# Transformer block: causal linear attention, GELU feed-forward, ternary feed-forward

A Trainium2 kernel in raw Bass, and a series of changes to it. Each change is traced through the code, then its result is given.

Each group of 512 tokens passes through layer norm, causal attention with an ELU-plus-one feature map, a GELU feed-forward and a second feed-forward with ternary weights. Every engine runs its own straight list of calls: `first()` covers the weight preparation, most of the first group and the start of the next, and `step(g)` interleaves the stages of neighbouring groups. Several products that need full precision are computed by `split3` from a high and a low part; for activations, the scalar engine copies the high part out of PSUM and the vector engine subtracts it to get the low part. Eight one-bank PSUM tensors (`bank_f`, `bank_y`, `bank_a`, `bank_p`, `bank_q`) are reused many times. Named semaphores, many with counts derived from call indices such as `g`, `h` and `t`, order the writes and reads across engines.

## The inputs

The reference program's inputs, by name, type and shape:

~~~text
L0_attn_x: float32 [8, 512, 256]
L0_attn_ln1_w: float32 [256]
L0_attn_ln1_b: float32 [256]
L0_attn_q_w: float32 [64, 256]
L0_attn_q_b: float32 [64]
L0_attn_k_w: float32 [64, 256]
L0_attn_k_b: float32 [64]
L0_attn_v_w: float32 [256, 256]
L0_attn_v_b: float32 [256]
L0_attn_o_w: float32 [256, 256]
L0_attn_o_b: float32 [256]
L0_attn_ln2_w: float32 [256]
L0_attn_ln2_b: float32 [256]
L0_attn_f1_w: float32 [1024, 256]
L0_attn_f1_b: float32 [1024]
L0_attn_f2_w: float32 [256, 1024]
L0_attn_f2_b: float32 [256]
L0_ffn_W_fc: float32 [1024, 256]
L0_ffn_ln_w: float32 [1024]
L0_ffn_ln_b: float32 [1024]
L0_ffn_W_proj: float32 [256, 1024]
~~~

## The kernel

This version passes the check below. Parts that the changes do not touch are left out, as marked.

~~~python
from contextlib import ExitStack
import concourse.bass as bass
from concourse import mybir
F32 = mybir.dt.float32
F32R = mybir.dt.float32r
ALU = mybir.AluOpType
ACT = mybir.ActivationFunctionType
AXX = mybir.AxisListType.X
P = 128
LN_EPS = 1e-5
ATTN_EPS = 1e-6
ABSMEAN_EPS = 1e-6
RH = 8
RG = 3
def build(nc, x, wqk_d, wv_d, wo_d, f1_d, f2_d, fc_d, pj_d, vec_d, rows_d, out):
    G, N, D = x.shape
    FQ = 64
    T = N // P
    KD = D // P
    H = f1_d.shape[2]
    KH = H // P
    VW = D + 2
    NV = vec_d.shape[1]
    assert (T, KD, KH, NV) == (4, 2, 8, 35)
    def tiles(dram, g, h):
        return dram[g].rearrange("(t p) d -> p t d", p=P)[:, 2 * h:2 * h + 2, :]
    with ExitStack() as ctx:
        def sb(name, shape, dt=F32):
            return ctx.enter_context(nc.sbuf_tensor(name, shape, dt))
        def sem(name):
            return ctx.enter_context(nc.semaphore(name))
        bank = {n: ctx.enter_context(nc.psum_tensor("bank_" + n, [P, 512], F32))
                for n in ("f0", "f1", "y0", "y1", "p", "a0", "a1", "a2")}
        bank_f, bank_y, bank_a = [[bank[c + n] for n in "01"] for c in "fya"]
        bank_p, bank_q = bank["p"], bank["a2"]
        def by_k(b):
            return b[:].rearrange("p (k n) -> p k n", k=KD)
        wqk = [sb("wqk_hi", [P, KD, P], F32R), sb("wqk_lo", [P, KD, P], F32R)]
        wvo = [sb("wvo_hi", [P, KD, D], F32R), sb("wvo_lo", [P, KD, D], F32R)]
        wf1 = [sb("wf1_hi", [P, KD, H], F32R), sb("wf1_lo", [P, KD, H], F32R)]
        wf2 = sb("wf2", [P, KH, D])
        wfc = sb("wfc_t", [P, KD, H], F32R)
        wpj = sb("wpj_t", [P, KH, D], F32R)
        ident = sb("ident", [P, P])
        mean_w = sb("mean_w", [P, P])
        mask = sb("mask", [P, P])
        neg_half = sb("neg_half", [P, 8])
        fence = sb("fence", [P, 1])
        vec = sb("vec", [P, NV])
        ln1w_c, ln1b_c, ln2w_c, ln2b_c, vb_c = [vec[:, 2 * n:2 * n + 2] for n in range(5)]
        qkb_c, f1b_c, ln3w_c, ln3b_c = vec[:, 10:11], vec[:, 11:19], vec[:, 19:27], vec[:, 27:35]
        qk_bias = sb("qk_bias", [P, 1])
        f1_bias = sb("f1_bias", [P, KH])
# ... lines 54 to 117 left out
        def _(sp):
# ... lines 119 to 136 left out
            sp.dma_start(fc_raw, fc_d).then_inc(s["fc_loaded"], 16)
            sp.wait_ge(s["wf1_lo"], 4)
            sp.wait_ge(s["f1b_done"], 1)
            sp.dma_start(pj_raw, pj_d).then_inc(s["pj_loaded"], 16)
# ... lines 141 to 149 left out
        def _(pe):
            def split3(ps, w, r, start, stop, skip=False):
                pe.matmul(ps, w[0], r[0], start=start, stop=False, skip_group_check=skip)
                pe.matmul(ps, w[0], r[1], start=False, stop=False, skip_group_check=skip)
                return pe.matmul(ps, w[1], r[0], start=False, stop=stop, skip_group_check=skip)
            def flip(b, src, h):
# ... lines 156 to 159 left out
                return mm
            def qkb():
                pe.wait_ge(s["wqk_loaded"], 16)
                pe.wait_ge(s["vec_loaded"], 16)
                for k in range(KD):
                    mm = pe.matmul(bank_f[0][:, 0:1], wqk_raw[:, k, :], ln1b_c[:, k:k + 1],
                                   start=(k == 0), stop=(k == KD - 1))
                mm.then_inc(s["qkb_done"], 1)
            def wvo_mm():
                pe.wait_ge(s["wv_loaded"], 16)
                pe.wait_ge(s["wo_loaded"], 16)
                for c in range(KD):
                    for k in range(KD):
                        mm = pe.matmul(bank_y[1][:, c * D:(c + 1) * D], wv_raw[:, k, c * P:(c + 1) * P],
                                       wo_raw[:, k, :], start=(k == 0), stop=(k == KD - 1))
                mm.then_inc(s["wvo_done"], 1)
            def bvo():
                pe.wait_ge(s["wide_ready"], 4)
                pe.wait_ge(s["wvo_copied"], 1)
                for n, rhs in enumerate((wo_raw[:, 0, :], wo_raw[:, 1, :], wvo_raw[:, 0, :], wvo_raw[:, 1, :])):
                    mm = pe.matmul(bank_p[:, 0:D], wide[:, n, :], rhs, start=(n == 0), stop=(n == 3))
                mm.then_inc(s["bvo_done"], 1)
            def f1b():
                pe.wait_ge(s["f1_loaded"], 16)
                pe.wait_ge(s["vec_loaded"], 16)
                for m in range(KH):
                    for k in range(KD):
                        mm = pe.matmul(bank_y[0][:, m:m + 1], f1_raw[:, k, m * P:(m + 1) * P], ln2b_c[:, k:k + 1],
                                       start=(k == 0), stop=(k == KD - 1))
                mm.then_inc(s["f1b_done"], 1)
            def theta_sum():
                pe.wait_ge(s["abs_summed"], 4)
                pe.wait_ge(s["wvo_lo"], 2)
                pe.wait_ge(s["sums_w"], 2)
                pe.matmul(bank_y[1][:, 0:4], mean_w[:], abs_sum[:], start=True, stop=True).then_inc(s["theta_sum"], 1)
            def cpj():
                pe.wait_ge(s["tern"], 4)
                pe.wait_ge(s["ln3_hi"], 2)
                pe.wait_ge(s["ln3_lo"], 2)
                pe.wait_ge(s["bo_ready"], 1)
                pe.wait_ge(s["eps_raw_ready"], 1)
                for k in range(KH):
                    mm = pe.matmul(bank_p[0:4, 0:D], ln3_split[:, k, :], wpj[:, k, :],
                                   start=(k == 0), stop=(k == KH - 1))
                mm.then_inc(s["cpj_done"], 1)
            def spread():
                pe.wait_ge(s["rows_ready"], 1)
                pe.wait_ge(s["select_ready"], 3)
                for r in range(2):
                    mm = pe.matmul(bank_p[:, r * D:(r + 1) * D], row_select[:, r, :], pj_rows,
                                   start=True, stop=True)
                mm.then_inc(s["spread_done"], 1)
            def tu(g, h):
                pe.wait_ge(s["u_ready"], 4 * g + 2 * h + 2)
                if g:
                    pe.wait_ge(s["z2_lo"], 2 * (g - 1) + h + 1)
                else:
                    pe.wait_ge(s["consts"], 2)
                flip(bank_a[h], u, h).then_inc(s["tu_done"], 1)
            def qk_mm(g):
                pe.wait_ge(s["u_lo"], 2 * g + 2)
                if g:
                    pe.wait_ge(s["xa_ready"], 4 * (g - 1) + 4)
                else:
                    pe.wait_ge(s["wqk_lo"], 2)
                for k in range(KD):
                    mm = split3(bank_q[:], [w[:, k, :] for w in wqk], [r[:, k, :] for r in uT],
                                k == 0, k == KD - 1)
                mm.then_inc(s["qk_done"], 1)
            def scores(g):
                pe.wait_ge(s["qk_lo"], 2 * g + 2)
                def block_of(ps, j, q0, q1):
                    pe.matmul(ps, k_stack[:, j * P:(j + 1) * P], q_stack[:, q0:q1], start=True, stop=False)
                    return pe.matmul(ps, k_lo[:, j * P:(j + 1) * P], q_stack[0:FQ, q0:q1], start=False, stop=True)
                for j in range(T):
                    mm = block_of(bank_q[:, j * P:(j + 1) * P], j, j * P, (j + 1) * P)
                mm.then_inc(s["s_done"], 1)
                block_of(bank_a[0][:, 0:3 * P], 0, P, N)
                block_of(bank_a[0][:, 3 * P:N], 2, 3 * P, N).then_inc(s["s_done"], 1)
                block_of(bank_a[1][:, 0:2 * P], 1, 2 * P, N).then_inc(s["s_done"], 1)
            def v_mm(g, h):
                pe.wait_ge(s["ae_lo" if h == 0 else "af_lo"], g + 1)
                if g == 0:
                    pe.wait_ge(s["wvo_lo"], 2)
                for j in range(2):
                    t = 2 * h + j
                    for k in range(KD):
                        mm = split3(bank_a[h][:, j * D:(j + 1) * D], [r[:, k, t * P:(t + 1) * P] for r in uT],
                                    [w[:, k, :] for w in wvo], k == 0, k == KD - 1)
                mm.then_inc(s["v_done"], 1)
            def attend(g, t):
                pe.wait_ge(s["v_lo"], 2 * g + t // 2 + 1)
                if t == 0:
                    pe.wait_ge(s["ad_lo"], g + 1)
                    if g == 0:
                        pe.wait_ge(s["eps_ready"], 1)
                        pe.wait_ge(s["rows_w"], 7)
                if t == 3:
                    pe.wait_ge(s["xa_ready"], 4 * g + 1)
                b = (bank_q, bank_a[0], bank_a[1], bank_q)[t]
                pe.matmul(b[:, 0:VW], ones_row[:], eps_row[:], start=True, stop=False)
                for j in range(t + 1):
                    if j == t:
                        w = [a[:, t * P:(t + 1) * P] for a in ad]
                    elif j == 1:
                        w = [a[:, (t - 2) * P:(t - 1) * P] for a in af]
                    else:
                        c = t - 1 if j == 0 else 3
                        w = [a[:, c * P:(c + 1) * P] for a in ae]
                    mm = split3(b[:, 0:VW], w, [r[:, j, :] for r in v], False, j == t)
                mm.then_inc(s["av_done"], 1)
            def tz2(g, h):
                pe.wait_ge(s["z2_ready"], 4 * g + 2 * h + 2)
                pe.wait_ge(s["xa_ready"], 4 * g + h + 2)
                flip(bank_a[h], z, h).then_inc(s["tz2_done"], 1)
            def f1(g, m):
                if m == 0:
                    pe.wait_ge(s["z2_lo"], 2 * g + 2)
                    if g == 0:
                        pe.wait_ge(s["wf1_lo"], 4)
                        pe.wait_ge(s["qk_bias_ready"], 1)
                if m >= 2:
                    pe.wait_ge(s["h_ready"], 8 * g + m - 1)
                elif g:
                    pe.wait_ge(s["h3_ready"], 8 * (g - 1) + m + 7)
                for k in range(KD):
                    mm = split3(bank_f[m % 2][:], [w[:, k, m * P:(m + 1) * P] for w in wf1],
                                [r[:, k, :] for r in z2T], k == 0, k == KD - 1)
                mm.then_inc(s["f1_done"], 1)
            def f2(g, k):
                if k == 0:
                    if g:
                        pe.wait_ge(s["g_lo"], 16 * (g - 1) + 16)
                    else:
                        pe.wait_ge(s["f2_loaded"], 16)
                        pe.wait_ge(s["f1_bias_ready"], 1)
                        pe.wait_ge(s["theta_ready"], 1)
                pe.wait_ge(s["h_ready"], 8 * g + k + 1)
                for t in range(T):
                    mm = pe.matmul(bank_y[t // 2][:, (t % 2) * D:(t % 2 + 1) * D],
                                   hring[:, (8 * g + k) % RH, t * P:(t + 1) * P], wf2[:, k, :],
                                   start=(k == 0 and t % 2 == 0), stop=(k == KH - 1), skip_group_check=True)
                mm.then_inc(s["f2_done"], 1)
            def tz3(g, h):
                pe.wait_ge(s["z3_ready"], 4 * g + 2 * h + 2)
                pe.wait_ge(s["h_ready"], 8 * g + 7 + h)
                flip(bank_f[h], z, h).then_inc(s["tz3_done"], 1)
            def fc(g, t, c):
                pe.wait_ge(s["z3_lo"], 2 * g + max(t // 2, c if t == 0 else 0) + 1)
                if t:
                    pe.wait_ge(s["h3_ready"], 8 * g + 2 * (t - 1) + c + 1)
# ... lines 311 to 331 left out
                if q == 0:
                    if g or h:
                        pe.wait_ge(s["out_ready"], 4 * g + 2 * h)
                    else:
                        pe.wait_ge(s["spread_ready"], 1)
                for i in range(2):
                    m = 2 * q + i
                    for t in range(2):
                        for part in range(2):
                            mm = pe.matmul(bank_p[:, t * D:(t + 1) * D],
                                           gr[part][:, (8 * g + 4 * h + q) % RG, i, t * P:(t + 1) * P], wpj[:, m, :],
                                           start=(m == 0 and t == 0 and part == 0), stop=(m == KH - 1 and part == 1),
                                           skip_group_check=True)
                mm.then_inc(s["pj_done"], 1)
            def first():
                qkb(); wvo_mm(); tu(0, 0); tu(0, 1); qk_mm(0); bvo(); f1b(); scores(0); v_mm(0, 0); v_mm(0, 1)
                attend(0, 0); attend(0, 1); attend(0, 2); attend(0, 3); tz2(0, 0); theta_sum(); tz2(0, 1); f1(0, 0)
                f1(0, 1); f1(0, 2); f1(0, 3); f2(0, 0); f2(0, 1); f2(0, 2); tu(1, 0); tu(1, 1); f1(0, 4); cpj()
                qk_mm(1); f2(0, 3); f1(0, 5); spread(); f1(0, 6); f2(0, 4); f2(0, 5); f1(0, 7); scores(1); f2(0, 6)
                f2(0, 7); v_mm(1, 0); v_mm(1, 1); attend(1, 0); attend(1, 1); tz3(0, 0); attend(1, 2); fc(0, 0, 0)
                tz3(0, 1); attend(1, 3); fc(0, 0, 1); fc(0, 1, 0); fc(0, 1, 1); tr(0, 0, 0); fc(0, 2, 0)
                tr(0, 0, 1); fc(0, 2, 1); tr(0, 0, 2); fc(0, 3, 0); proj(0, 0, 0); tr(0, 0, 3); tz2(1, 0)
                fc(0, 3, 1); proj(0, 0, 1); tz2(1, 1); tr(0, 1, 0); proj(0, 0, 2); proj(0, 0, 3)
            def step(g):
                f1(g, 0); tu(g + 1, 0); tr(g - 1, 1, 1); f1(g, 1); f1(g, 2); f1(g, 3); tr(g - 1, 1, 2)
                tr(g - 1, 1, 3); proj(g - 1, 1, 0); f1(g, 4); tu(g + 1, 1); f1(g, 5); f1(g, 6); qk_mm(g + 1)
                f2(g, 0); f2(g, 1); f2(g, 2); f2(g, 3); f2(g, 4); f2(g, 5); scores(g + 1); f1(g, 7); f2(g, 6)
                f2(g, 7); v_mm(g + 1, 0); v_mm(g + 1, 1); proj(g - 1, 1, 1); proj(g - 1, 1, 2); proj(g - 1, 1, 3)
                attend(g + 1, 0); tz3(g, 0); attend(g + 1, 1); tz3(g, 1); attend(g + 1, 2); fc(g, 0, 0); fc(g, 0, 1)
                fc(g, 1, 0); fc(g, 1, 1); attend(g + 1, 3); tr(g, 0, 0); fc(g, 2, 0); tr(g, 0, 1); fc(g, 2, 1)
                tr(g, 0, 2); proj(g, 0, 0); tr(g, 0, 3); tz2(g + 1, 0); fc(g, 3, 0); proj(g, 0, 1); fc(g, 3, 1)
# ... lines 363 to 383 left out
        def _(act):
            def wqk_hi():
                act.wait_ge(s["wqk_loaded"], 16)
                act.wait_ge(s["vec_loaded"], 16)
                for k in range(KD):
                    act.activation(wqk[0][:, k, :], wqk_raw[:, k, :], ACT.Copy,
                                   scale=ln1w_c[:, k:k + 1]).then_inc(s["wqk_hi"], 1)
            def wvo_hi():
                act.wait_ge(s["wvo_done"], 1)
                act.wait_ge(s["vec_loaded"], 16)
                act.activation(wvo_raw.rearrange("p k d -> p (k d)"), bank_y[1][:], ACT.Copy).then_inc(s["wvo_copied"], 1)
                for k in range(KD):
                    act.activation(wvo[0][:, k, :], bank_y[1][:, k * D:(k + 1) * D], ACT.Copy,
                                   scale=ln1w_c[:, k:k + 1]).then_inc(s["wvo_hi"], 1)
            def eps_split():
                act.wait_ge(s["eps_raw_ready"], 1)
                act.wait_ge(s["rows_w"], 7)
                act.activation(eps_row[0:1, :], eps_raw[0:1, :], ACT.Copy).then_inc(s["eps_hi_ready"], 1)
                act.activation(eps_hi[32:33, :], eps_raw[32:33, :], ACT.Copy).then_inc(s["eps_hi_ready"], 1)
            def wf1_hi(n):
                k, half = n // 2, n % 2
                act.wait_ge(s["f1_loaded"], 16)
                act.wait_ge(s["vec_loaded"], 16)
                cols = slice(half * 512, (half + 1) * 512)
                act.activation(wf1[0][:, k, cols], f1_raw[:, k, cols], ACT.Copy,
                               scale=ln2w_c[:, k:k + 1]).then_inc(s["wf1_hi"], 1)
            def abs_part(n):
                raw = (fc_raw, pj_raw)[n // 2][:, n % 2, :]
                act.wait_ge(s[("fc_loaded", "pj_loaded")[n // 2]], 16)
                if n:
                    act.wait_ge(s["abs_summed"], n)
                act.activation(scratch, raw, ACT.Abs, accum_out=abs_sum[:, n:n + 1]).then_inc(s["abs_summed"], 1)
            def ln3_hi():
                act.wait_ge(s["vec_loaded"], 16)
                act.activation(ln3_split[:, :, 0], ln3w_c, ACT.Copy).then_inc(s["ln3_hi"], 1)
                act.activation(ln3_split[:, :, 1], ln3b_c, ACT.Copy).then_inc(s["ln3_hi"], 1)
            def rows():
                act.wait_ge(s["cpj_done"], 1)
                act.activation(pj_rows, bank_p[0:4, 0:D], ACT.Copy).then_inc(s["rows_ready"], 1)
            def spread_copy():
                act.wait_ge(s["spread_done"], 1)
                act.activation(pj_rows_b[:].rearrange("p r d -> p (r d)"), bank_p[:], ACT.Copy).then_inc(s["spread_ready"], 1)
            def normalise(dst, src, n, t, row, ready):
                bias, scale = [a[n][:, row, t:t + 1] if n == 0 else a[n][:, t:t + 1] for a in (sh, rs)]
                act.activation(dst[:, t, :], src[:, t, :], ACT.Identity, bias=bias, scale=scale).then_inc(s[ready], 1)
            def u_norm(g, h):
                act.wait_ge(s["ln1_sh"], 2 * g + 1)
                if g:
                    act.wait_ge(s["tu_done"], 2 * (g - 1) + h + 1)
                for t in (2 * h, 2 * h + 1):
                    normalise(u, x_sb, 0, t, 1, "u_ready")
            def n1(g):
                act.wait_ge(s["ln1_sh"], 2 * g + 2)
                if g:
                    act.wait_ge(s["z2_ready"], 4 * g)
                    act.wait_ge(s["xs_ready"], 2 * g)
                for t in range(T):
                    normalise(xa, x_sb, 0, t, 0, "n1_ready")
            def u_hi(g, h):
                act.wait_ge(s["tu_done"], 2 * g + h + 1)
                if g:
                    act.wait_ge(s["v_done"], 2 * (g - 1) + h + 1)
                act.activation(uT[0][:, :, 2 * h * P:(2 * h + 2) * P], by_k(bank_a[h]), ACT.Copy).then_inc(s["u_hi"], 1)
            def qk_exp(g):
                act.wait_ge(s["qk_relu_ready"], g + 1)
                act.activation(bank_q[:], bank_q[:], ACT.Exp, bias=qk_bias[:]).then_inc(s["qk_exp_ready"], 1)
            def qk_hi(g):
                act.wait_ge(s["qk_ready"], g + 1)
                if g:
                    act.wait_ge(s["s_done"], 3 * g)
                act.activation(q_stack[0:FQ, :], bank_q[0:FQ, :], ACT.Copy).then_inc(s["qk_hi"], 1)
                act.activation(k_stack[FQ:P, :], bank_q[FQ:P, :], ACT.Copy).then_inc(s["qk_hi"], 1)
                act.activation(k_stack[0:FQ, :], bank_q[FQ:P, :], ACT.Copy).then_inc(s["qk_hi"], 1)
            def ad_hi(g):
                act.wait_ge(s["ad_masked"], g + 1)
                if g:
                    act.wait_ge(s["av_done"], 4 * g)
                act.activation(ad[0][:], bank_q[:], ACT.Copy).then_inc(s["ad_hi"], 1)
            def ae_hi(g):
                act.wait_ge(s["s_done"], 3 * g + 2)
                if g:
                    act.wait_ge(s["av_done"], 4 * g)
                act.activation(ae[0][:], bank_a[0][:], ACT.Copy).then_inc(s["ae_hi"], 1)
            def af_hi(g):
                act.wait_ge(s["s_done"], 3 * g + 3)
                if g:
                    act.wait_ge(s["av_done"], 4 * g)
                act.activation(af[0][:], bank_a[1][:, 0:2 * P], ACT.Copy).then_inc(s["af_hi"], 1)
            def v_hi(g, h):
                act.wait_ge(s["v_done"], 2 * g + h + 1)
                if g:
                    act.wait_ge(s["av_done"], 4 * g)
                act.activation(v[0][:, 2 * h:2 * h + 2, 0:D], by_k(bank_a[h]), ACT.Copy).then_inc(s["v_hi"], 1)
            def z2_norm(g, h):
                act.wait_ge(s["ln2_sh"], 2 * g + h + 1)
                if g:
                    act.wait_ge(s["tz3_done"], 2 * (g - 1) + h + 1)
                for t in (2 * h, 2 * h + 1):
                    normalise(z, xa, 1, t, 0, "z2_ready")
            def z2_hi(g, h):
                act.wait_ge(s["tz2_done"], 2 * g + h + 1)
                if g:
                    act.wait_ge(s["f1_done"], 8 * g)
                act.activation(z2T[0][:, :, 2 * h * P:(2 * h + 2) * P], by_k(bank_a[h]), ACT.Copy).then_inc(s["z2_hi"], 1)
            def gelu(g, m):
                act.wait_ge(s["f1_done"], 8 * g + m + 1)
                if 8 * g + m >= RH:
                    act.wait_ge(s["f2_done"], 8 * g + m - RH + 1)
                elif m == 0:
                    act.wait_ge(s["f1_bias_ready"], 1)
                elif m == 5:
                    act.wait_ge(s["spread_done"], 1)
                act.activation(hring[:, (8 * g + m) % RH, :], bank_f[m % 2][:], ACT.Gelu,
                               bias=f1_bias[:, m:m + 1]).then_inc(s["h_ready"], 1)
# ... lines 498 to 502 left out
            def z3_hi(g, h):
                act.wait_ge(s["tz3_done"], 2 * g + h + 1)
                if g:
                    act.wait_ge(s["fc_done"], 8 * (g - 1) + 4 * h + 4)
                act.activation(z3T[0][:, :, 2 * h * P:(2 * h + 2) * P], by_k(bank_f[h]), ACT.Copy).then_inc(s["z3_hi"], 1)
            def gelu3(g, t, c):
                act.wait_ge(s["fc_done"], 8 * g + 2 * t + c + 1)
                if g:
                    act.wait_ge(s["ln4_bn"], 8 * (g - 1) + 2 * t + c + 1)
                    act.wait_ge(s["tr_done"], 8 * (g - 1) + 4 * (t // 2) + 2 * c + 2)
                elif t == 0 and c == 0:
                    act.wait_ge(s["tern"], 4)
                act.activation(h3[:, t, c * 512:(c + 1) * 512], bank_f[c][:], ACT.Gelu).then_inc(s["h3_ready"], 1)
            def g_hi(g, h, q):
                n = 8 * g + 4 * h + q
                act.wait_ge(s["tr_done"], n + 1)
                if n >= RG:
                    act.wait_ge(s["pj_done"], n - RG + 1)
                for i in range(2):
                    m = 2 * q + i
                    act.activation(gr[0][:, n % RG, i, :], bank_y[q % 2][:, i * D:(i + 1) * D], ACT.Copy,
                                   scale=ln3w_c[:, m:m + 1]).then_inc(s["g_hi"], 1)
            def first():
                ln3_hi(); wqk_hi(); u_norm(0, 0); u_norm(0, 1); u_hi(0, 0); u_hi(0, 1); wvo_hi(); qk_exp(0)
                wf1_hi(0); qk_hi(0); wf1_hi(1); n1(0); ae_hi(0); af_hi(0); wf1_hi(2); wf1_hi(3); ad_hi(0)
                v_hi(0, 0); eps_split(); v_hi(0, 1); abs_part(0); abs_part(1); abs_part(2); abs_part(3)
                z2_norm(0, 0); z2_norm(0, 1); z2_hi(0, 0); z2_hi(0, 1); gelu(0, 0); gelu(0, 1); gelu(0, 2)
                u_norm(1, 0); gelu(0, 3); u_norm(1, 1); u_hi(1, 0); u_hi(1, 1); gelu(0, 4); rows(); n1(1); qk_exp(1)
                gelu(0, 5); qk_hi(1); spread_copy(); gelu(0, 6); gelu(0, 7); ae_hi(1); ad_hi(1); af_hi(1)
                v_hi(1, 0); v_hi(1, 1); z3_norm(0, 0); z3_hi(0, 0); z3_norm(0, 1); z3_hi(0, 1); gelu3(0, 0, 0)
                gelu3(0, 0, 1); gelu3(0, 1, 0); gelu3(0, 1, 1); g_hi(0, 0, 0); gelu3(0, 2, 0); g_hi(0, 0, 1)
                gelu3(0, 2, 1); z2_norm(1, 0); g_hi(0, 0, 2); gelu3(0, 3, 0); z2_norm(1, 1); z2_hi(1, 0)
                g_hi(0, 0, 3); z2_hi(1, 1); g_hi(0, 1, 0); u_norm(2, 0); gelu3(0, 3, 1)
            def step(g):
                u_norm(g + 1, 1); gelu(g, 0); gelu(g, 1); g_hi(g - 1, 1, 1); gelu(g, 2); g_hi(g - 1, 1, 2)
                gelu(g, 3); g_hi(g - 1, 1, 3); u_hi(g + 1, 0); gelu(g, 4); u_hi(g + 1, 1); qk_exp(g + 1); gelu(g, 5)
                qk_hi(g + 1); n1(g + 1); gelu(g, 6); ad_hi(g + 1); gelu(g, 7); af_hi(g + 1); ae_hi(g + 1)
                v_hi(g + 1, 0); v_hi(g + 1, 1); z3_norm(g, 0); z3_norm(g, 1); z3_hi(g, 0); z3_hi(g, 1)
                gelu3(g, 0, 0); gelu3(g, 0, 1); gelu3(g, 1, 0); gelu3(g, 1, 1); g_hi(g, 0, 0); gelu3(g, 2, 0)
                g_hi(g, 0, 1); z2_norm(g + 1, 0); gelu3(g, 2, 1); g_hi(g, 0, 2); z2_hi(g + 1, 0); z2_norm(g + 1, 1)
                gelu3(g, 3, 0); g_hi(g, 0, 3); gelu3(g, 3, 1); z2_hi(g + 1, 1); u_norm(g + 2, 0); g_hi(g, 1, 0)
# ... lines 544 to 560 left out
        def _(dve):
            def consts():
                dve.memset(neg_half[:], -0.5).then_inc(s["sums_w"], 1)
                dve.memset(mean_w[:], 1.0 / H).then_inc(s["sums_w"], 1)
                dve.memset(v[0][:, :, D:D + 1].bitcast(F32), 1.0).then_inc(s["rows_w"], 1)
                dve.memset(v[0][:, :, D + 1:VW].bitcast(F32), 0.0).then_inc(s["rows_w"], 1)
                dve.memset(v[1][:, :, D:VW].bitcast(F32), 0.0).then_inc(s["rows_w"], 1)
                dve.memset(ones_row[:].bitcast(F32), 1.0).then_inc(s["rows_w"], 1)
                dve.memset(eps_row[:].bitcast(F32), 0.0).then_inc(s["rows_w"], 1)
                dve.memset(eps_raw[:, D:D + 1], ATTN_EPS).then_inc(s["rows_w"], 1)
                dve.memset(eps_raw[:, D + 1:VW], 0.0).then_inc(s["rows_w"], 1)
            def wqk_lo():
                for k in range(KD):
                    dve.wait_ge(s["wqk_hi"], k + 1)
                    dve.scalar_tensor_tensor(wqk[1][:, k, :], wqk_raw[:, k, :], ln1w_c[:, k:k + 1],
                                             wqk[0][:, k, :].bitcast(F32), ALU.mult, ALU.subtract).then_inc(s["wqk_lo"], 1)
            def qk_bias_add():
                dve.wait_ge(s["qkb_done"], 1)
                dve.wait_ge(s["vec_loaded"], 16)
                dve.tensor_tensor(qk_bias[:], bank_f[0][:, 0:1], qkb_c, ALU.add).then_inc(s["qk_bias_ready"], 1)
            def wide_cols():
                dve.wait_ge(s["vec_loaded"], 16)
                dve.wait_ge(s["sums_w"], 2)
                for n, col in enumerate((vb_c[:, 0:1], vb_c[:, 1:2], ln1b_c[:, 0:1], ln1b_c[:, 1:2])):
                    dve.tensor_scalar(wide[:, n, :], mean_w[:], 0.0, col, ALU.mult, ALU.add).then_inc(s["wide_ready"], 1)
            def wvo_lo():
                dve.wait_ge(s["wvo_hi"], 2)
                for k in range(KD):
                    dve.scalar_tensor_tensor(wvo[1][:, k, :], bank_y[1][:, k * D:(k + 1) * D], ln1w_c[:, k:k + 1],
                                             wvo[0][:, k, :].bitcast(F32), ALU.mult, ALU.subtract).then_inc(s["wvo_lo"], 1)
            def bo_rows():
                dve.wait_ge(s["bvo_done"], 1)
                dve.tensor_scalar(eps_raw[:, 0:D], bank_p[0:33, 0:D], -ATTN_EPS, None, ALU.mult).then_inc(s["eps_raw_ready"], 1)
                dve.wait_ge(s["rows_loaded"], 16)
                dve.tensor_tensor(bo_b[:], bank_p[:, 0:D], ob_b, ALU.add).then_inc(s["bo_ready"], 1)
            def eps_lo():
                dve.wait_ge(s["eps_hi_ready"], 2)
                dve.tensor_tensor(eps_row[32:33, :], eps_raw[32:33, :], eps_hi[32:33, :].bitcast(F32),
                                  ALU.subtract).then_inc(s["eps_ready"], 1)
            def wf1_lo(n):
                k, half = n // 2, n % 2
                cols = slice(half * 512, (half + 1) * 512)
                dve.wait_ge(s["wf1_hi"], n + 1)
                dve.scalar_tensor_tensor(wf1[1][:, k, cols], f1_raw[:, k, cols], ln2w_c[:, k:k + 1],
                                         wf1[0][:, k, cols].bitcast(F32), ALU.mult, ALU.subtract).then_inc(s["wf1_lo"], 1)
            def f1_bias_add():
                dve.wait_ge(s["f1b_done"], 1)
                dve.tensor_tensor(f1_bias[:], bank_y[0][:, 0:KH], f1b_c, ALU.add).then_inc(s["f1_bias_ready"], 1)
            def threshold():
                dve.wait_ge(s["theta_sum"], 1)
                dve.tensor_reduce(abs_tot[:], bank_y[1][:, 0:4].rearrange("p (w n) -> p w n", w=2),
                                  AXX, ALU.add).then_inc(s["theta_ready"], 1)
                dve.wait_ge(s["theta_ready"], 1)
                dve.tensor_scalar(theta[:, 0:2], abs_tot[:], 0.5 * H / (H * D), 0.5 * ABSMEAN_EPS,
                                  ALU.mult, ALU.add).then_inc(s["theta_ready"], 1)
                dve.wait_ge(s["theta_ready"], 2)
                dve.tensor_scalar(theta[:, 2:4], theta[:, 0:2], -1.0, None, ALU.mult).then_inc(s["theta_ready"], 1)
            def ternary(n):
                w, k = n // 2, n % 2
                raw = (fc_raw, pj_raw)[w][:, k, :]
                dst = wfc[:, k, :] if w == 0 else wpj[:, 4 * k:4 * k + 4, :].rearrange("p m d -> p (m d)")
                dve.wait_ge(s["theta_ready"], 3)
                if n:
                    dve.wait_ge(s["tern"], n)
                dve.tensor_scalar(scratch, raw, theta[:, 2 + w:3 + w], None, ALU.is_lt).then_inc(s["low"], 1)
                dve.wait_ge(s["low"], n + 1)
                dve.scalar_tensor_tensor(dst, raw, theta[:, w:w + 1], scratch, ALU.is_gt, ALU.subtract).then_inc(s["tern"], 1)
            def ln3_lo():
                dve.wait_ge(s["ln3_hi"], 2)
                for c, src in enumerate((ln3w_c, ln3b_c)):
                    dve.tensor_tensor(ln3_split[:, :, 2 + c], src, ln3_split[:, :, c].bitcast(F32),
                                      ALU.subtract).then_inc(s["ln3_lo"], 1)
            def selectors():
                dve.wait_ge(s["consts"], 2)
# ... lines 635 to 655 left out
            def ln1_stats(g):
                for t in range(T):
                    dve.wait_ge(s[f"x_loaded{t // 2}"], 16 * g + 16)
                    dve.bn_stats(bn[0][:, t, :], x_sb[:, t, :]).then_inc(s["ln1_bn"], 1)
                aggregate(0, range(T), 4 * g + 4, 4 * g + 4)
                if g:
                    dve.wait_ge(s["ln1_rs"], g)
                dve.tensor_scalar(ve[0][:, 0, :], mv[0][:, :, 1], 1.0, LN_EPS, ALU.mult, ALU.add).then_inc(s["ln1_ve"], 1)
                dve.tensor_scalar(ve[0][:, 1, :], mv[0][:, :, 1], 1.0 + LN_EPS, LN_EPS * LN_EPS,
                                  ALU.mult, ALU.add).then_inc(s["ln1_ve"], 1)
            def ln1_shift(g):
                dve.wait_ge(s["ln1_rs"], g + 1)
                for row in (1, 0):
                    dve.scalar_tensor_tensor(sh[0][:, row, :], mv[0][:, :, 0], -1.0, rs[0][:, row, :],
                                             ALU.mult, ALU.mult).then_inc(s["ln1_sh"], 1)
            def lo_part(dst, b, hi, ready):
                dve.tensor_tensor(dst, b, hi.bitcast(F32), ALU.subtract).then_inc(s[ready], 1)
            def u_lo(g, h):
                dve.wait_ge(s["u_hi"], 2 * g + h + 1)
                cols = slice(2 * h * P, (2 * h + 2) * P)
                lo_part(uT[1][:, :, cols], by_k(bank_a[h]), uT[0][:, :, cols], "u_lo")
            def qk_max(g):
                dve.wait_ge(s["qk_done"], g + 1)
                if g == 0:
                    dve.wait_ge(s["qk_bias_ready"], 1)
                dve.tensor_scalar(qk_relu[:], bank_q[:], qk_bias[:], 0.0, ALU.add, ALU.max).then_inc(s["qk_relu_ready"], 1)
            def qk_sum(g):
                dve.wait_ge(s["qk_exp_ready"], g + 1)
                dve.scalar_tensor_tensor(bank_q[:], bank_q[:], 1.0, qk_relu[:], ALU.min, ALU.add).then_inc(s["qk_ready"], 1)
            def qk_lo(g):
                dve.wait_ge(s["qk_hi"], 3 * g + 3)
                lo_part(q_stack[FQ:P, :], bank_q[0:FQ, :], q_stack[0:FQ, :], "qk_lo")
                lo_part(k_lo[:], bank_q[FQ:P, :], k_stack[FQ:P, :], "qk_lo")
            def ad_mask(g):
                dve.wait_ge(s["s_done"], 3 * g + 1)
                if g == 0:
                    dve.wait_ge(s["consts"], 2)
                diag = bank_q[:].rearrange("p (j n) -> p j n", j=T)
                dve.tensor_tensor(diag, diag, mask[:].unsqueeze(1).to_broadcast([P, T, P]), ALU.mult).then_inc(s["ad_masked"], 1)
            def ad_lo(g):
                dve.wait_ge(s["ad_hi"], g + 1)
                lo_part(ad[1][:], bank_q[:], ad[0][:], "ad_lo")
            def ae_lo(g):
                dve.wait_ge(s["ae_hi"], g + 1)
                lo_part(ae[1][:], bank_a[0][:], ae[0][:], "ae_lo")
            def af_lo(g):
                dve.wait_ge(s["af_hi"], g + 1)
                lo_part(af[1][:], bank_a[1][:, 0:2 * P], af[0][:], "af_lo")
            def v_lo(g, h):
                dve.wait_ge(s["v_hi"], 2 * g + h + 1)
                lo_part(v[1][:, 2 * h:2 * h + 2, 0:D], by_k(bank_a[h]), v[0][:, 2 * h:2 * h + 2, 0:D], "v_lo")
            def attn_out(g, t):
                b = (bank_q, bank_a[0], bank_a[1], bank_q)[t]
                dve.wait_ge(s["av_done"], 4 * g + t + 1)
                dve.reciprocal(rden[:, t:t + 1], b[:, D:D + 1]).then_inc(s["rden_ready"], 1)
                dve.wait_ge(s["rden_ready"], 4 * g + t + 1)
                dve.wait_ge(s["n1o_ready"], 2 * g + t // 2 + 1)
                dve.scalar_tensor_tensor(xa[:, t, :], b[:, 0:D], rden[:, t:t + 1], xa[:, t, :],
                                         ALU.mult, ALU.add).then_inc(s["xa_ready"], 1)
            def ln2_stats(g, t):
                dve.wait_ge(s["xa_ready"], 4 * g + t + 1)
                dve.bn_stats(bn[1][:, t, :], xa[:, t, :]).then_inc(s["ln2_bn"], 1)
            def ln2_var(g, h):
                aggregate(1, (2 * h, 2 * h + 1), 4 * g + 2 * h + 2, 4 * g + 2 * h + 2)
                variance(1, g, h)
            def ln2_shift(g, h):
                shift(1, g, h)
            def z2_lo(g, h):
                dve.wait_ge(s["z2_hi"], 2 * g + h + 1)
                cols = slice(2 * h * P, (2 * h + 2) * P)
                lo_part(z2T[1][:, :, cols], by_k(bank_a[h]), z2T[0][:, :, cols], "z2_lo")
# ... lines 727 to 758 left out
                n = 8 * g + 4 * h + q
                dve.wait_ge(s["g_hi"], 2 * n + 2)
                for i in range(2):
                    m = 2 * q + i
                    dve.scalar_tensor_tensor(gr[1][:, n % RG, i, :], bank_y[q % 2][:, i * D:(i + 1) * D],
                                             ln3w_c[:, m:m + 1], gr[0][:, n % RG, i, :].bitcast(F32),
                                             ALU.mult, ALU.subtract).then_inc(s["g_lo"], 1)
            def output(g, h):
                dve.wait_ge(s["pj_done"], 8 * g + 4 * h + 4)
                for t in (2 * h, 2 * h + 1):
                    dve.wait_ge(s["corrected"], 4 * g + t + 1)
                    dve.scalar_tensor_tensor(yc[:, t, :], bank_p[:, (t % 2) * D:(t % 2 + 1) * D], rs[3][:, t:t + 1],
                                             yc[:, t, :], ALU.mult, ALU.add).then_inc(s["out_ready"], 1)
            def first():
                consts(); ln1_stats(0); wqk_lo(); qk_bias_add(); ln1_shift(0); u_lo(0, 0); u_lo(0, 1); wide_cols()
                wvo_lo(); qk_max(0); bo_rows(); ln3_lo(); qk_sum(0); wf1_lo(0); qk_lo(0); wf1_lo(1); ad_mask(0)
                ae_lo(0); af_lo(0); f1_bias_add(); wf1_lo(2); wf1_lo(3); ad_lo(0); v_lo(0, 0); eps_lo(); v_lo(0, 1)
                attn_out(0, 0); ln2_stats(0, 0); attn_out(0, 1); ln2_stats(0, 1); attn_out(0, 2); ln2_var(0, 0)
                ln2_stats(0, 2); attn_out(0, 3); ln2_stats(0, 3); ln2_var(0, 1); ln2_shift(0, 0); ln2_shift(0, 1)
                threshold(); z2_lo(0, 0); z2_lo(0, 1); ln1_stats(1); ternary(0); ln1_shift(1); ternary(1)
                ternary(2); selectors(); ternary(3); u_lo(1, 0); u_lo(1, 1); qk_max(1); qk_sum(1); qk_lo(1)
                ad_mask(1); ad_lo(1); ae_lo(1); af_lo(1); y_sum(0, 0); ln3_stats(0, 0); y_sum(0, 1); v_lo(1, 0)
                ln3_shift(0, 0); ln3_stats(0, 1); v_lo(1, 1); ln3_shift(0, 1); z3_lo(0, 0); attn_out(1, 0)
                ln2_stats(1, 0); attn_out(1, 1); ln2_stats(1, 1); z3_lo(0, 1); ln2_var(1, 0); attn_out(1, 2)
                ln2_stats(1, 2); ln4_stats(0, 0); ln2_shift(1, 0); attn_out(1, 3); ln2_stats(1, 3); g_lo(0, 0, 0)
                ln2_var(1, 1); g_lo(0, 0, 1); ln2_shift(1, 1); ln1_stats(2); g_lo(0, 0, 2); z2_lo(1, 0)
                g_lo(0, 0, 3); z2_lo(1, 1); ln1_shift(2); ln4_stats(0, 1); ln4_var(0, 0); g_lo(0, 1, 0)
            def step(g):
                correct(g - 1, 0); output(g - 1, 0); g_lo(g - 1, 1, 1); g_lo(g - 1, 1, 2); u_lo(g + 1, 0)
                ln4_stats(g - 1, 2); u_lo(g + 1, 1); g_lo(g - 1, 1, 3); ln4_stats(g - 1, 3); ln4_var(g - 1, 1)
                qk_max(g + 1); qk_sum(g + 1); qk_lo(g + 1); ad_mask(g + 1); correct(g - 1, 1); ae_lo(g + 1)
                ad_lo(g + 1); af_lo(g + 1); y_sum(g, 0); ln3_stats(g, 0); y_sum(g, 1); ln3_stats(g, 1)
# ... lines 791 to 817 left out
            def consts():
                pool.memset(ident[:], 0.0).then_inc(s["memsets"], 1)
                pool.memset(mask[:], 1.0).then_inc(s["memsets"], 1)
                pool.wait_ge(s["memsets"], 2)
                pool.affine_select(out=ident[:], in_=ident[:], compare_op=ALU.not_equal, fill=1.0, base=0,
                                   pattern=[[-1, P]], channel_multiplier=1).then_inc(s["consts"], 1)
                pool.affine_select(out=mask[:], in_=mask[:], compare_op=ALU.is_ge, fill=0.0, base=0,
                                   pattern=[[1, P]], channel_multiplier=-1).then_inc(s["consts"], 1)
# ... lines 826 to 878 left out
            def first():
                consts(); ln1_rstd(0); xpb(0); n1o(0); ln2_rstd(0, 0); ln2_rstd(0, 1); xs(0); ln1_rstd(1); n1o(1)
                ln3_rstd(0, 0); ln3_rstd(0, 1); y_cpj(0); xpb(1); ln2_rstd(1, 0); ln2_rstd(1, 1); ln1_rstd(2); xs(1)
                ln4_rstd(0, 0)
# ... lines 883 to 893 left out
_INS = ["L0_attn_x", "L0_attn_ln1_w", "L0_attn_ln1_b", "L0_attn_q_w", "L0_attn_q_b", "L0_attn_k_w", "L0_attn_k_b",
        "L0_attn_v_w", "L0_attn_v_b", "L0_attn_o_w", "L0_attn_o_b", "L0_attn_ln2_w", "L0_attn_ln2_b", "L0_attn_f1_w",
        "L0_attn_f1_b", "L0_attn_f2_w", "L0_attn_f2_b", "L0_ffn_W_fc", "L0_ffn_ln_w", "L0_ffn_ln_b", "L0_ffn_W_proj"]
def kernel(**inputs):
# ... lines 898 to 921 left out
    for name, a in laid.items():
        a = _np.ascontiguousarray(a)
        arrays[f"in_{name}"] = a
        args.append(nc.dram_tensor(f"in_{name}", a.shape, _mybir.dt.from_np(a.dtype), kind="ExternalInput").ap())
    args.append(nc.dram_tensor("out", x.shape, _mybir.dt.float32, kind="ExternalOutput").ap())
# ... lines 927 to 930 left out
~~~

## The check

Each version is built for the chip and then run in the instruction-level simulator with its race detector on. The run must end, and the outputs must be finite and agree with the reference within bounds. A version can fail by a data race (a PSUM bank conflict among them), a semaphore race, a deadlock, NaN or inf, wrong values, a read of memory that it has not written, or a refusal by the build. The simulator fills memory that was never written with NaN and refuses most reads of bytes that still belong to an earlier tile.

## Change 1, to the kernel above

~~~diff
--- before.py
+++ after.py
@@ -35,6 +35,8 @@
         bank_p, bank_q = bank["p"], bank["a2"]
         def by_k(b):
             return b[:].rearrange("p (k n) -> p k n", k=KD)
+        def v_bank(g, h):
+            return bank_a[h] if g else bank_f[h]
         wqk = [sb("wqk_hi", [P, KD, P], F32R), sb("wqk_lo", [P, KD, P], F32R)]
         wvo = [sb("wvo_hi", [P, KD, D], F32R), sb("wvo_lo", [P, KD, D], F32R)]
         wf1 = [sb("wf1_hi", [P, KD, H], F32R), sb("wf1_lo", [P, KD, H], F32R)]
@@ -238,9 +240,11 @@
                 block_of(bank_a[0][:, 3 * P:N], 2, 3 * P, N).then_inc(s["s_done"], 1)
                 block_of(bank_a[1][:, 0:2 * P], 1, 2 * P, N).then_inc(s["s_done"], 1)
             def v_mm(g, h):
-                pe.wait_ge(s["ae_lo" if h == 0 else "af_lo"], g + 1)
-                if g == 0:
+                if g:
+                    pe.wait_ge(s["ae_lo" if h == 0 else "af_lo"], g + 1)
+                else:
                     pe.wait_ge(s["wvo_lo"], 2)
+                    pe.wait_ge(s["qk_bias_ready"], 1)
                 for j in range(2):
                     t = 2 * h + j
                     for k in range(KD):
@@ -254,6 +258,8 @@
                     if g == 0:
                         pe.wait_ge(s["eps_ready"], 1)
                         pe.wait_ge(s["rows_w"], 7)
+                if g == 0 and t in (1, 2):
+                    pe.wait_ge(s[("ae_lo", "af_lo")[t - 1]], 1)
                 if t == 3:
                     pe.wait_ge(s["xa_ready"], 4 * g + 1)
                 b = (bank_q, bank_a[0], bank_a[1], bank_q)[t]
@@ -344,7 +350,7 @@
                                            skip_group_check=True)
                 mm.then_inc(s["pj_done"], 1)
             def first():
-                qkb(); wvo_mm(); tu(0, 0); tu(0, 1); qk_mm(0); bvo(); f1b(); scores(0); v_mm(0, 0); v_mm(0, 1)
+                qkb(); wvo_mm(); tu(0, 0); tu(0, 1); qk_mm(0); bvo(); v_mm(0, 0); v_mm(0, 1); scores(0); f1b()
                 attend(0, 0); attend(0, 1); attend(0, 2); attend(0, 3); tz2(0, 0); theta_sum(); tz2(0, 1); f1(0, 0)
                 f1(0, 1); f1(0, 2); f1(0, 3); f2(0, 0); f2(0, 1); f2(0, 2); tu(1, 0); tu(1, 1); f1(0, 4); cpj()
                 qk_mm(1); f2(0, 3); f1(0, 5); spread(); f1(0, 6); f2(0, 4); f2(0, 5); f1(0, 7); scores(1); f2(0, 6)
@@ -473,7 +479,7 @@
                 act.wait_ge(s["v_done"], 2 * g + h + 1)
                 if g:
                     act.wait_ge(s["av_done"], 4 * g)
-                act.activation(v[0][:, 2 * h:2 * h + 2, 0:D], by_k(bank_a[h]), ACT.Copy).then_inc(s["v_hi"], 1)
+                act.activation(v[0][:, 2 * h:2 * h + 2, 0:D], by_k(v_bank(g, h)), ACT.Copy).then_inc(s["v_hi"], 1)
             def z2_norm(g, h):
                 act.wait_ge(s["ln2_sh"], 2 * g + h + 1)
                 if g:
@@ -524,8 +530,8 @@
                                    scale=ln3w_c[:, m:m + 1]).then_inc(s["g_hi"], 1)
             def first():
                 ln3_hi(); wqk_hi(); u_norm(0, 0); u_norm(0, 1); u_hi(0, 0); u_hi(0, 1); wvo_hi(); qk_exp(0)
-                wf1_hi(0); qk_hi(0); wf1_hi(1); n1(0); ae_hi(0); af_hi(0); wf1_hi(2); wf1_hi(3); ad_hi(0)
-                v_hi(0, 0); eps_split(); v_hi(0, 1); abs_part(0); abs_part(1); abs_part(2); abs_part(3)
+                wf1_hi(0); qk_hi(0); v_hi(0, 0); v_hi(0, 1); n1(0); eps_split(); wf1_hi(1); ad_hi(0)
+                ae_hi(0); af_hi(0); wf1_hi(2); wf1_hi(3); abs_part(0); abs_part(1); abs_part(2); abs_part(3)
                 z2_norm(0, 0); z2_norm(0, 1); z2_hi(0, 0); z2_hi(0, 1); gelu(0, 0); gelu(0, 1); gelu(0, 2)
                 u_norm(1, 0); gelu(0, 3); u_norm(1, 1); u_hi(1, 0); u_hi(1, 1); gelu(0, 4); rows(); n1(1); qk_exp(1)
                 gelu(0, 5); qk_hi(1); spread_copy(); gelu(0, 6); gelu(0, 7); ae_hi(1); ad_hi(1); af_hi(1)
@@ -703,7 +709,7 @@
                 lo_part(af[1][:], bank_a[1][:, 0:2 * P], af[0][:], "af_lo")
             def v_lo(g, h):
                 dve.wait_ge(s["v_hi"], 2 * g + h + 1)
-                lo_part(v[1][:, 2 * h:2 * h + 2, 0:D], by_k(bank_a[h]), v[0][:, 2 * h:2 * h + 2, 0:D], "v_lo")
+                lo_part(v[1][:, 2 * h:2 * h + 2, 0:D], by_k(v_bank(g, h)), v[0][:, 2 * h:2 * h + 2, 0:D], "v_lo")
             def attn_out(g, t):
                 b = (bank_q, bank_a[0], bank_a[1], bank_q)[t]
                 dve.wait_ge(s["av_done"], 4 * g + t + 1)
@@ -771,8 +777,8 @@
                                              yc[:, t, :], ALU.mult, ALU.add).then_inc(s["out_ready"], 1)
             def first():
                 consts(); ln1_stats(0); wqk_lo(); qk_bias_add(); ln1_shift(0); u_lo(0, 0); u_lo(0, 1); wide_cols()
-                wvo_lo(); qk_max(0); bo_rows(); ln3_lo(); qk_sum(0); wf1_lo(0); qk_lo(0); wf1_lo(1); ad_mask(0)
-                ae_lo(0); af_lo(0); f1_bias_add(); wf1_lo(2); wf1_lo(3); ad_lo(0); v_lo(0, 0); eps_lo(); v_lo(0, 1)
+                wvo_lo(); qk_max(0); bo_rows(); ln3_lo(); qk_sum(0); wf1_lo(0); qk_lo(0); v_lo(0, 0); v_lo(0, 1); eps_lo(); ad_mask(0)
+                wf1_lo(1); ad_lo(0); ae_lo(0); af_lo(0); wf1_lo(2); wf1_lo(3); f1_bias_add()
                 attn_out(0, 0); ln2_stats(0, 0); attn_out(0, 1); ln2_stats(0, 1); attn_out(0, 2); ln2_var(0, 0)
                 ln2_stats(0, 2); attn_out(0, 3); ln2_stats(0, 3); ln2_var(0, 1); ln2_shift(0, 0); ln2_shift(0, 1)
                 threshold(); z2_lo(0, 0); z2_lo(0, 1); ln1_stats(1); ternary(0); ln1_shift(1); ternary(1)
~~~

The change adds `v_bank`, which returns `bank_f` for the first group, uses it in `v_hi` and `v_lo`, edits the waits of `v_mm` and `attend`, and reorders the first-group calls on three engines. Two things are to be checked: whether `v_mm(0, h)` writes the same bank that `v_hi(0, h)` and `v_lo(0, h)` read, and whether every wait in the reordered `first()` lists can be met.

For `g == 0` the helper returns `bank_f[h]`, and `v_hi` and `v_lo` now read `by_k(v_bank(g, h))`, all 512 columns of that bank. `v_mm(0, h)` keeps its destination `bank_a[h][:, j * D:(j + 1) * D]`. Of the tensor engine's calls up to `v_mm(0, 0)`, `qkb()` writes `bank_f[0][:, 0:1]`, and the others write `bank_y[1]`, `bank_a`, `bank_q` and `bank_p`. The next writer of `bank_f[0]`, `f1(0, 0)`, stands behind `attend(0, 0)`, which waits for `v_lo` at 1. Writer and readers disagree on the bank.

`v_mm(0, h)` waits for `wvo_lo` at 2 and `qk_bias_ready` at 1, both raised ahead of `v_lo(0, 0)`; so is `qk_lo`, which `scores(0)` needs at 2. No circle holds back `v_done`.

`v_hi(0, 0)` therefore starts at `v_done` 1 and reads 511 columns of `bank_f[0]` that were never written. No call reads the product left in `bank_a[h]`; `scores(0)` overwrites all of `bank_a[0]` and half of `bank_a[1]`, which is not what fails here.

Verdict: it reads memory that it has not written, or goes out of bounds.

Result: the version read memory that it had not written, or went out of bounds.

~~~text
RuntimeError: Attempt to read data for psum tensor bank_f0 (id: 1) accessed memory that's partially uninitialized
~~~

## Change 2, to the kernel above

~~~diff
--- before.py
+++ after.py
@@ -35,6 +35,8 @@
         bank_p, bank_q = bank["p"], bank["a2"]
         def by_k(b):
             return b[:].rearrange("p (k n) -> p k n", k=KD)
+        def v_bank(g, h):
+            return bank_a[h] if g else bank_f[h]
         wqk = [sb("wqk_hi", [P, KD, P], F32R), sb("wqk_lo", [P, KD, P], F32R)]
         wvo = [sb("wvo_hi", [P, KD, D], F32R), sb("wvo_lo", [P, KD, D], F32R)]
         wf1 = [sb("wf1_hi", [P, KD, H], F32R), sb("wf1_lo", [P, KD, H], F32R)]
@@ -238,13 +240,15 @@
                 block_of(bank_a[0][:, 3 * P:N], 2, 3 * P, N).then_inc(s["s_done"], 1)
                 block_of(bank_a[1][:, 0:2 * P], 1, 2 * P, N).then_inc(s["s_done"], 1)
             def v_mm(g, h):
-                pe.wait_ge(s["ae_lo" if h == 0 else "af_lo"], g + 1)
-                if g == 0:
+                if g:
+                    pe.wait_ge(s["ae_lo" if h == 0 else "af_lo"], g + 1)
+                else:
                     pe.wait_ge(s["wvo_lo"], 2)
+                    pe.wait_ge(s["qk_bias_ready"], 1)
                 for j in range(2):
                     t = 2 * h + j
                     for k in range(KD):
-                        mm = split3(bank_a[h][:, j * D:(j + 1) * D], [r[:, k, t * P:(t + 1) * P] for r in uT],
+                        mm = split3(v_bank(g, h)[:, j * D:(j + 1) * D], [r[:, k, t * P:(t + 1) * P] for r in uT],
                                     [w[:, k, :] for w in wvo], k == 0, k == KD - 1)
                 mm.then_inc(s["v_done"], 1)
             def attend(g, t):
@@ -254,6 +258,8 @@
                     if g == 0:
                         pe.wait_ge(s["eps_ready"], 1)
                         pe.wait_ge(s["rows_w"], 7)
+                if g == 0 and t in (1, 2):
+                    pe.wait_ge(s[("ae_lo", "af_lo")[t - 1]], 1)
                 if t == 3:
                     pe.wait_ge(s["xa_ready"], 4 * g + 1)
                 b = (bank_q, bank_a[0], bank_a[1], bank_q)[t]
@@ -344,7 +350,7 @@
                                            skip_group_check=True)
                 mm.then_inc(s["pj_done"], 1)
             def first():
-                qkb(); wvo_mm(); tu(0, 0); tu(0, 1); qk_mm(0); bvo(); f1b(); scores(0); v_mm(0, 0); v_mm(0, 1)
+                qkb(); wvo_mm(); tu(0, 0); tu(0, 1); qk_mm(0); bvo(); v_mm(0, 0); v_mm(0, 1); scores(0); f1b()
                 attend(0, 0); attend(0, 1); attend(0, 2); attend(0, 3); tz2(0, 0); theta_sum(); tz2(0, 1); f1(0, 0)
                 f1(0, 1); f1(0, 2); f1(0, 3); f2(0, 0); f2(0, 1); f2(0, 2); tu(1, 0); tu(1, 1); f1(0, 4); cpj()
                 qk_mm(1); f2(0, 3); f1(0, 5); spread(); f1(0, 6); f2(0, 4); f2(0, 5); f1(0, 7); scores(1); f2(0, 6)
@@ -473,7 +479,7 @@
                 act.wait_ge(s["v_done"], 2 * g + h + 1)
                 if g:
                     act.wait_ge(s["av_done"], 4 * g)
-                act.activation(v[0][:, 2 * h:2 * h + 2, 0:D], by_k(bank_a[h]), ACT.Copy).then_inc(s["v_hi"], 1)
+                act.activation(v[0][:, 2 * h:2 * h + 2, 0:D], by_k(v_bank(g, h)), ACT.Copy).then_inc(s["v_hi"], 1)
             def z2_norm(g, h):
                 act.wait_ge(s["ln2_sh"], 2 * g + h + 1)
                 if g:
@@ -524,8 +530,8 @@
                                    scale=ln3w_c[:, m:m + 1]).then_inc(s["g_hi"], 1)
             def first():
                 ln3_hi(); wqk_hi(); u_norm(0, 0); u_norm(0, 1); u_hi(0, 0); u_hi(0, 1); wvo_hi(); qk_exp(0)
-                wf1_hi(0); qk_hi(0); wf1_hi(1); n1(0); ae_hi(0); af_hi(0); wf1_hi(2); wf1_hi(3); ad_hi(0)
-                v_hi(0, 0); eps_split(); v_hi(0, 1); abs_part(0); abs_part(1); abs_part(2); abs_part(3)
+                wf1_hi(0); qk_hi(0); v_hi(0, 0); v_hi(0, 1); n1(0); eps_split(); wf1_hi(1); ad_hi(0)
+                ae_hi(0); af_hi(0); wf1_hi(2); wf1_hi(3); abs_part(0); abs_part(1); abs_part(2); abs_part(3)
                 z2_norm(0, 0); z2_norm(0, 1); z2_hi(0, 0); z2_hi(0, 1); gelu(0, 0); gelu(0, 1); gelu(0, 2)
                 u_norm(1, 0); gelu(0, 3); u_norm(1, 1); u_hi(1, 0); u_hi(1, 1); gelu(0, 4); rows(); n1(1); qk_exp(1)
                 gelu(0, 5); qk_hi(1); spread_copy(); gelu(0, 6); gelu(0, 7); ae_hi(1); ad_hi(1); af_hi(1)
@@ -703,7 +709,7 @@
                 lo_part(af[1][:], bank_a[1][:, 0:2 * P], af[0][:], "af_lo")
             def v_lo(g, h):
                 dve.wait_ge(s["v_hi"], 2 * g + h + 1)
-                lo_part(v[1][:, 2 * h:2 * h + 2, 0:D], by_k(bank_a[h]), v[0][:, 2 * h:2 * h + 2, 0:D], "v_lo")
+                lo_part(v[1][:, 2 * h:2 * h + 2, 0:D], by_k(v_bank(g, h)), v[0][:, 2 * h:2 * h + 2, 0:D], "v_lo")
             def attn_out(g, t):
                 b = (bank_q, bank_a[0], bank_a[1], bank_q)[t]
                 dve.wait_ge(s["av_done"], 4 * g + t + 1)
@@ -771,8 +777,8 @@
                                              yc[:, t, :], ALU.mult, ALU.add).then_inc(s["out_ready"], 1)
             def first():
                 consts(); ln1_stats(0); wqk_lo(); qk_bias_add(); ln1_shift(0); u_lo(0, 0); u_lo(0, 1); wide_cols()
-                wvo_lo(); qk_max(0); bo_rows(); ln3_lo(); qk_sum(0); wf1_lo(0); qk_lo(0); wf1_lo(1); ad_mask(0)
-                ae_lo(0); af_lo(0); f1_bias_add(); wf1_lo(2); wf1_lo(3); ad_lo(0); v_lo(0, 0); eps_lo(); v_lo(0, 1)
+                wvo_lo(); qk_max(0); bo_rows(); ln3_lo(); qk_sum(0); wf1_lo(0); qk_lo(0); v_lo(0, 0); v_lo(0, 1); eps_lo(); ad_mask(0)
+                wf1_lo(1); ad_lo(0); ae_lo(0); af_lo(0); wf1_lo(2); wf1_lo(3); f1_bias_add()
                 attn_out(0, 0); ln2_stats(0, 0); attn_out(0, 1); ln2_stats(0, 1); attn_out(0, 2); ln2_var(0, 0)
                 ln2_stats(0, 2); attn_out(0, 3); ln2_stats(0, 3); ln2_var(0, 1); ln2_shift(0, 0); ln2_shift(0, 1)
                 threshold(); z2_lo(0, 0); z2_lo(0, 1); ln1_stats(1); ternary(0); ln1_shift(1); ternary(1)
~~~

The change routes the first group's value product through `bank_f` in `v_mm`, `v_hi` and `v_lo`, replaces waits in `v_mm`, adds waits in `attend`, and reorders three `first()` lists. Two things are to be checked: whether `bank_f` is free of other readers and writers from `v_mm(0, h)` until `v_lo(0, h)`, and whether `attend(0, 1)` and `attend(0, 2)` overwrite `bank_a` only after `ae_lo` and `af_lo` read it.

`qkb()` writes column 0 of `bank_f[0]`, and `qk_bias_add()` reads it and raises `qk_bias_ready`; `v_mm(0, h)` waits for that count of 1 before it writes `bank_f[h]`. `v_hi(0, h)` waits for `v_done` at `h + 1`, and `v_lo(0, h)` waits for `v_hi` at `h + 1`, so the two readers take turns. The next writers are `f1(0, 0)` and `f1(0, 1)`. They stand behind `attend(0, 0)`, which waits for `v_lo` 1, and `attend(0, 2)`, which waits for `v_lo` 2. `bank_f` is private for the whole span.

`scores(0)` fills `bank_a[0]` by its second `s_done` increment and the first 256 columns of `bank_a[1]` by its third. `ae_hi(0)` waits for 2, `af_hi(0)` for 3, and `ae_lo(0)` and `af_lo(0)` follow those copies. `attend(0, 1)` and `attend(0, 2)` write the two banks after `ae_lo` 1 and `af_lo` 1. Both splits precede `attn_out(0, 0)` in the vector list and need nothing from `attend`, so the waits are met with every read finished.

The reordered lists close no circle. `v_mm(0, h)` and `scores(0)` need vector counts that are all raised ahead of `v_lo(0, 0)`, and so do `n1(0)` and `eps_split()`, which stand behind `v_hi(0, h)` in the scalar list. `f1b()` waits for loads alone, and `f1_bias_add()` stands behind `ad_mask(0)`, which already needs `scores(0)`.

Verdict: it passes the check.

Result: the version passed the check.

## Change 3, to the kernel above

~~~diff
--- before.py
+++ after.py
@@ -344,7 +344,7 @@
                                            skip_group_check=True)
                 mm.then_inc(s["pj_done"], 1)
             def first():
-                qkb(); wvo_mm(); tu(0, 0); tu(0, 1); qk_mm(0); bvo(); f1b(); scores(0); v_mm(0, 0); v_mm(0, 1)
+                qkb(); wvo_mm(); tu(0, 0); tu(0, 1); qk_mm(0); bvo(); v_mm(0, 0); v_mm(0, 1); scores(0); f1b()
                 attend(0, 0); attend(0, 1); attend(0, 2); attend(0, 3); tz2(0, 0); theta_sum(); tz2(0, 1); f1(0, 0)
                 f1(0, 1); f1(0, 2); f1(0, 3); f2(0, 0); f2(0, 1); f2(0, 2); tu(1, 0); tu(1, 1); f1(0, 4); cpj()
                 qk_mm(1); f2(0, 3); f1(0, 5); spread(); f1(0, 6); f2(0, 4); f2(0, 5); f1(0, 7); scores(1); f2(0, 6)
~~~

The change reorders the tensor engine's `first()` list so that `v_mm(0, 0)` and `v_mm(0, 1)` precede `scores(0)` and `f1b()` follows it. Two things are to be checked: whether the waits of `v_mm(0, h)` on `ae_lo` and `af_lo` can be met by work not queued behind them, and whether `bank_a[h]` keeps the value product until `v_hi` and `v_lo` have read it.

`v_mm(0, 0)` opens with `pe.wait_ge(s["ae_lo" if h == 0 else "af_lo"], g + 1)`, so it needs `ae_lo` at 1 while the count is 0. The increment comes from `ae_lo(0)`, which stands directly behind `ad_mask(0)` in the vector list. The vector engine reaches `ad_mask(0)`, since the calls ahead of it need the tensor engine only as far as `bvo()`. `ad_mask(0)` waits for `s_done` at 1, and `ae_hi(0)` on the scalar engine waits for `s_done` at 2. `scores(0)` raises `s_done`, and it now stands behind `v_mm(0, 0)`.

The circle is closed: the tensor engine waits for `ae_lo(0)`, the vector engine waits at `ad_mask(0)` for `scores(0)`, and `scores(0)` waits its turn behind the tensor engine's blocked call.

In `bank_a[h]` lies a second fault. `scores(0)` overwrites these banks after waiting only for `qk_lo`, and `v_hi(0, 0)` stands behind `ae_hi(0)`, which needs those scores. It is never met, because `v_mm(0, 0)` stops first and writes nothing.

Verdict: it deadlocks.

Result: the version deadlocked.

~~~text
DeadlockException: Deadlock detected!
simulate(): machine quiescent with 9 timeline(s) still parked — deadlock:
  Core 0: PE waits for DVE, DVE waits for PE.
  Core 0: PE is stuck at I-173 (EventSemaphore, just before kernel.py:152): ae_lo (Sem171) is 0 and must be >= 1. DVE I-4675 (TensorTensor, kernel.py:672) would add 1, but comes 2 instructions after I-4672, where DVE is stuck; 7 more instructions would add to it.
  Core 0: DVE is stuck at I-4672 (EventSemaphore, just before kernel.py:694): s_done (Sem166) is 0 and must be >= 1. PE I-208 (Matmult, kernel.py:233) would add 1, but comes 33 instructions after I-173, where PE is stuck; 23 more instructions would add to it.
[cut]
~~~

## Change 4, on top of change 2

~~~diff
--- before.py
+++ after.py
@@ -777,8 +777,8 @@
                                              yc[:, t, :], ALU.mult, ALU.add).then_inc(s["out_ready"], 1)
             def first():
                 consts(); ln1_stats(0); wqk_lo(); qk_bias_add(); ln1_shift(0); u_lo(0, 0); u_lo(0, 1); wide_cols()
-                wvo_lo(); qk_max(0); bo_rows(); ln3_lo(); qk_sum(0); wf1_lo(0); qk_lo(0); v_lo(0, 0); v_lo(0, 1); eps_lo(); ad_mask(0)
-                wf1_lo(1); ad_lo(0); ae_lo(0); af_lo(0); wf1_lo(2); wf1_lo(3); f1_bias_add()
+                wvo_lo(); qk_max(0); bo_rows(); ln3_lo(); qk_sum(0); wf1_lo(0); qk_lo(0); wf1_lo(1); ad_mask(0)
+                ae_lo(0); af_lo(0); f1_bias_add(); wf1_lo(2); wf1_lo(3); ad_lo(0); v_lo(0, 0); eps_lo(); v_lo(0, 1)
                 attn_out(0, 0); ln2_stats(0, 0); attn_out(0, 1); ln2_stats(0, 1); attn_out(0, 2); ln2_var(0, 0)
                 ln2_stats(0, 2); attn_out(0, 3); ln2_stats(0, 3); ln2_var(0, 1); ln2_shift(0, 0); ln2_shift(0, 1)
                 threshold(); z2_lo(0, 0); z2_lo(0, 1); ln1_stats(1); ternary(0); ln1_shift(1); ternary(1)
~~~

The change moves `v_lo(0, 0)`, `eps_lo()` and `v_lo(0, 1)` behind the score splits and weight splits in the vector engine's `first()` list, and `f1_bias_add()` forward. Two things are to be checked: whether the vector engine's order and the other engines' orders leave no cycle of waits, and whether `bank_f[h]` holds the value product untouched until the later `v_lo(0, h)` reads it.

`wf1_lo(1)` waits for `wf1_hi` at 2, and `wf1_hi(1)` stands behind `v_hi(0, 0)`, `v_hi(0, 1)`, `n1(0)` and `eps_split()`. Those need `v_done` at 1 and 2, `ln1_sh` at 2, `eps_raw_ready` at 1 and `rows_w` at 7. `v_mm(0, h)` supplies the first after `wvo_lo` 2 and `qk_bias_ready` 1; all the vector calls involved stand ahead of `wf1_lo(1)`. `ad_mask(0)` needs `scores(0)`, which needs `qk_lo` 2, also ahead. `ad_hi(0)` follows `ad_masked` and then `ae_hi(0)` and `af_hi(0)` feed `ae_lo(0)` and `af_lo(0)`. `f1_bias_add()` needs `f1b()`, directly behind `scores(0)`. `attend(0, 0)` is the first tensor call to wait on the moved `v_lo` and `eps_ready`. The waits form no cycle.

After `v_mm(0, h)` the tensor list runs `scores(0)` into `bank_q` and `bank_a`, `f1b()` into `bank_y[0]`, and `attend` into `bank_q` and `bank_a`. `f1(0, 0)` and `f1(0, 1)` next write `bank_f`, behind `attend(0, 2)` and its `v_lo` count of 2. The product survives until both late reads.

Verdict: it passes the check.

Result: the version passed the check.

## Change 5, on top of change 2

~~~diff
--- before.py
+++ after.py
@@ -350,7 +350,7 @@
                                            skip_group_check=True)
                 mm.then_inc(s["pj_done"], 1)
             def first():
-                qkb(); wvo_mm(); tu(0, 0); tu(0, 1); qk_mm(0); bvo(); v_mm(0, 0); v_mm(0, 1); scores(0); f1b()
+                qkb(); wvo_mm(); tu(0, 0); tu(0, 1); qk_mm(0); bvo(); f1b(); scores(0); v_mm(0, 0); v_mm(0, 1)
                 attend(0, 0); attend(0, 1); attend(0, 2); attend(0, 3); tz2(0, 0); theta_sum(); tz2(0, 1); f1(0, 0)
                 f1(0, 1); f1(0, 2); f1(0, 3); f2(0, 0); f2(0, 1); f2(0, 2); tu(1, 0); tu(1, 1); f1(0, 4); cpj()
                 qk_mm(1); f2(0, 3); f1(0, 5); spread(); f1(0, 6); f2(0, 4); f2(0, 5); f1(0, 7); scores(1); f2(0, 6)
~~~

The change places `f1b()` and `scores(0)` ahead of `v_mm(0, 0)` and `v_mm(0, 1)` in the tensor engine's `first()` list, leaving the other engines' lists alone. Two things are to be checked: whether `scores(0)` and `v_mm(0, h)` wait on nothing that sits behind `v_hi(0, h)` or `v_lo(0, h)`, and whether `bank_a` and `bank_f` are each read out before their next write.

`scores(0)` waits for `qk_lo` at 2, raised twice by `qk_lo(0)`, which stands ahead of `v_lo(0, 0)` in the vector list. `qk_lo(0)` needs `qk_hi` at 3 from `qk_hi(0)`, ahead of `v_hi(0, 0)` in the scalar list. `f1b()` waits for `f1_loaded` and `vec_loaded`, the same loads that `wf1_hi(0)` waits for ahead of `qk_hi(0)`. `v_mm(0, h)` waits for `wvo_lo` 2 and `qk_bias_ready` 1, both from vector calls ahead of `qk_max(0)`. Nothing needed stands behind `v_hi(0, h)` or `v_lo(0, h)`.

`qk_mm(0)` waits for `u_lo` 2, so `bank_a` has been read before `scores(0)` writes it. `ae_lo(0)` and `af_lo(0)` follow `ae_hi(0)` and `af_hi(0)`, and `attend(0, 1)` and `attend(0, 2)` wait for their counts of 1. For `bank_f[0]`, `qk_bias_ready` marks the read of the `qkb()` column. `f1(0, 0)` and `f1(0, 1)` write `bank_f` behind `attend(0, 2)`, which waits for `v_lo` 2. Each bank is read out before its next write.

Verdict: it passes the check.

Result: the version passed the check.
